# A change to a kernel

A Trainium2 kernel in raw Bass. Each change is traced through the code before it is run; then its result is given, and at the end why.

## The inputs

From the reference program:

~~~python
kernel_name = 'mk_adaln_ffn_d1_seqx_r8_f2ea4c'
~~~

The reference program's inputs, by name, type and shape:

~~~text
x: float32 [32, 32, 256]
itok_B_0_6: int32 [32]
L0_cond_W: float32 [256, 256]
L0_cond_A: float32 [8, 16, 256]
L0_cond_Bm: float32 [8, 256, 16]
L0_cond_scalings: float32 [8]
L0_ffn_w_gate: float32 [8, 256]
L0_ffn_w1: float32 [8, 704, 256]
L0_ffn_w2: float32 [8, 256, 704]
L0_ffn_w3: float32 [8, 704, 256]
~~~

## The kernel

This version passes the check below. Parts that the changes do not touch are left out, as marked.

~~~python
from contextlib import ExitStack
import concourse.bass as bass
from concourse import mybir
P = 128
TOKENS = 1024
DIM = 256
KC = DIM // P
HALF = 512
HALVES = TOKENS // HALF
BATCH, SEQ = 32, 32
ADAPTERS, RANK = 8, 16
EXPERTS = 8
HIDDEN = 704
FULL = HIDDEN // P
TAIL = HIDDEN - FULL * P
TILES = TOKENS // P
PAIRS = EXPERTS // 2
TOP = 2
IN_HALF = TILES // HALVES
ITEM_COLS = 2 * KC * P
TAILS_AT = FULL * ITEM_COLS
DOWN_AT = TAILS_AT + KC * 2 * TAIL
W_COLS = DOWN_AT + FULL * DIM
STACK_AT = W_COLS
HI_COLS = W_COLS + DIM
SLOT_COLS = HI_COLS + W_COLS
RING = 4
RING_SHIFT = 2
PIECES = [slice(0, 2 * ITEM_COLS), slice(2 * ITEM_COLS, DOWN_AT), slice(DOWN_AT, W_COLS)]
HI_PIECES = [PIECES[0], PIECES[1], slice(DOWN_AT, HI_COLS)]
RAW_LOADS = [16, 16, 48]
PK_A = 0
PK_W = PK_A + KC * P
PK_B = PK_W + KC * DIM
PK_G = PK_B + DIM
PK_S = PK_G + KC * EXPERTS
PK_COLS = PK_S + 1
SLOTS = (TOP * TOKENS + EXPERTS * (P - 1)) // P
STEPS = 3
ITEMS = SLOTS * STEPS
WIDTH = [4 * P, 4 * P, 3 * P]
UNITS = [2 * P, 2 * P, P + TAIL]
CHOICES = TOP * TILES
SELECTED = 1
GU_BANKS = 4
HBUFS = 3
WARM_UP = 11
DIRECT = 2
SENT = SLOTS - DIRECT
PER_WORD = 6
WORDS = (SLOTS + 1) // PER_WORD
BITS = 4
GATHERED = 3
EARLY_SENDS = 5
LATE_SLOTS = (1, GATHERED + 1)
FIRST_TILES = 4
LOADED = [(GATHERED + 1, 6), (6, 10), (10, 14), (14, SLOTS)]
SCATTERED = {4: (0, 2), 5: (2, 4), 6: (4, 5), 7: (5, 7)}
PACE = 42
SHARES_AT = ITEMS - 22
SHARE_PARTS = 6
SHARES_BEHIND = 12
STAGED = 1
STAGED_LOW = 3
Q_IN = 128.0
LUT_MIN = -128.0
EXP_POLY = [1.2659316303564871e-11, 9.735014572243017e-09, 6.169693278934574e-06,
            0.0031588352285325527, 1.2130615711212158, 310.5437927246094, 39749.59375]
KEY_OFFSET = 8.0 * (1 - LUT_MIN / 2)
ROUND_SIGNED = 1.5 * 2.0 ** 23
ROUND_POSITIVE = 2.0 ** 23
ALU = mybir.AluOpType
ACT = mybir.ActivationFunctionType
# ... lines 74 to 79 left out
AX_X = mybir.AxisListType.X
def moe_kernel(nc, x_dram, pack_dram, idx_dram, w_dram, wtail_dram, comb_dram, out_dram):
    c_dram = nc.dram_tensor("cond_rows", (TOKENS, DIM), F32, kind="Internal").ap()
    xs_dram = nc.dram_tensor("slot_rows", (SLOTS * P, DIM), F32, kind="Internal").ap()
    y_dram = nc.dram_tensor("expert_rows", (TOP * TOKENS + SLOTS * P, DIM), F32, kind="Internal").ap()
    share_dram = nc.dram_tensor("shares", (P * TOP * TILES, 1), F32, kind="Internal").ap()
    with ExitStack() as ctx:
        def sb(name, shape, dt=F32):
            return ctx.enter_context(nc.sbuf_tensor(name, shape, dt))
        def ps(name):
            return ctx.enter_context(nc.psum_tensor(name, [P, HALF], F32))
        def sem(name):
            return ctx.enter_context(nc.semaphore(name))
        zeros = sb("zeros", [P, P], F32R)
        ident = sb("ident", [P, P])
        before = sb("before", [P, P], F16)
# ... lines 96 to 121 left out
        pos = sb("pos", [P, CHOICES], U16)
        pos_i = sb("pos_i", [P, CHOICES], U32)
        row_of = sb("row_of", [P, CHOICES], U16)
        slot_of = sb("slot_of", [P, CHOICES], U16)
        hot_r = sb("hot_r", [P, P, CHOICES], F16)
        hot_s = sb("hot_s", [P, SLOTS + 1, CHOICES], F16)
        tok_s = sb("tok_s", [P, SLOTS + 1, CHOICES], F16)
        src_i = sb("src_i", [P, SLOTS + 1], U32)
        code = sb("code", [P, SLOTS + 1])
        second = sb("second", [P, SLOTS + 1])
        token = sb("token", [P, SLOTS + 1])
        spare = sb("spare", [P, SLOTS + 1])
        dst_i = sb("dst_i", [P, SLOTS + 1], U32)
        weight = sb("weight", [P, CHOICES])
        weight_sum = sb("weight_sum", [P, TILES])
        share_at = sb("share_at", [P, DIRECT], U32)
        share = sb("share", [P, DIRECT])
        place = sb("place", [P, DIRECT])
        idx = sb("idx", [P, BATCH], I32)
        idx_f = sb("idx_f", [P, BATCH])
        adapter_i = sb("adapter_i", [P, 1], I32)
        adapter_f = sb("adapter_f", [P, 1])
        adapter_mask = sb("adapter_mask", [P, BATCH])
        rows = sb("rows", [P, SLOTS, DIM])
        xs_hi = [sb(f"xs_hi{i}", [P, KC * P], F32R) for i in range(2)]
        xs_lo = [sb(f"xs_lo{i}", [P, KC * P], F32R) for i in range(2)]
        sg = [sb(f"sg{i}", [P, 2 * P]) for i in range(2)]
        hid = [sb(f"hid{i}", [P, 2 * P]) for i in range(HBUFS)]
        h_hi = [sb(f"h_hi{i}", [P, 2 * P], F32R) for i in range(HBUFS)]
        h_lo = [sb(f"h_lo{i}", [P, 2 * P], F32R) for i in range(HBUFS)]
        raw_low_tail = sb("raw_low_tail", [P, DIM])
        raw = sb("raw", [P, HI_COLS])
        stage = rows[:, SLOTS - HI_COLS // DIM:, :].rearrange("p s d -> p (s d)")
        with ExitStack() as early:
            def sb_early(name, shape, dt=F32):
                return early.enter_context(nc.sbuf_tensor(name, shape, dt))
            x = sb_early("x", [P, KC, TOKENS])
            x_hi = sb_early("x_hi", [P, KC, TOKENS], F32R)
            x_lo = sb_early("x_lo", [P, KC, TOKENS], F32R)
            pack = sb_early("pack", [P, PK_COLS])
            pk_hi = sb_early("pk_hi", [P, PK_G], F32R)
            pk_lo = sb_early("pk_lo", [P, PK_G], F32R)
            xa = [sb_early(f"xa{i}", [P, HALF]) for i in range(HALVES)]
            c_rows = sb_early("c_rows", [P, TILES, DIM])
            w_t = sb_early("w_t", [P, KC, KC, P])
            b_t = sb_early("b_t", [P, KC, P])
            xa_hi = [sb_early(f"xa_hi{i}", [P, HALF], F32R) for i in range(HALVES)]
            xa_lo = [sb_early(f"xa_lo{i}", [P, HALF], F32R) for i in range(HALVES)]
            g_both = sb_early("g_both", [P, KC + 1, P], F32R)
            logits = sb_early("logits", [P, TOKENS])
        with ExitStack() as under:
            at_low = ((STAGED_LOW + RING_SHIFT) % RING) * SLOT_COLS + HI_COLS
            under.enter_context(nc.sbuf_tensor("under_raw_low", [P, at_low], F32))
            raw_low = under.enter_context(nc.sbuf_tensor("raw_low", [P, W_COLS], F32))
        w_all = sb("w_all", [P, RING * SLOT_COLS], F32R)
        y_back = rows[:, 0:TOP * TILES, :].rearrange("p (k t) d -> p k t d", k=TOP)
        picks = logits[:, :].rearrange("p (t r) -> p t r", r=P)
        x_back = raw[:, 0:KC * TOKENS].rearrange("p (c t) -> p c t", c=KC)
        out_sb = raw[:, KC * TOKENS:2 * KC * TOKENS].rearrange("p (c t) -> p c t", c=KC)
        here = ((EXPERTS // 2 + RING_SHIFT) % RING) * SLOT_COLS
        hot_out = w_all[:, here:here + DIRECT * TOKENS].rearrange("p (l t) -> p l t", l=DIRECT)
        here += DIRECT * TOKENS
        y_hi = w_all[:, here:here + DIRECT * DIM].rearrange("p (l d) -> p l d", l=DIRECT)
        here += DIRECT * DIM
        y_lo = w_all[:, here:here + DIRECT * DIM].rearrange("p (l d) -> p l d", l=DIRECT)
        tokens = iota_r[:, 0:TOKENS // CHOICES, :].rearrange("p a b -> p (a b)")
        gu = [ps(f"gu{i}") for i in range(GU_BANKS)]
        ht = [ps(f"ht{i}") for i in range(2)]
        ya = ps("ya")
        xt = ps("xt")
        x_in = [sem(f"x_in{i}") for i in range(3)]
        pack_a_in = sem("pack_a_in")
        pack_in = sem("pack_in")
        idx_in = sem("idx_in")
        raw_in = [sem(f"raw_in{k}") for k in range(len(PIECES))]
        pool_step = sem("pool_step")
        zeros_ready = sem("zeros_ready")
        consts_ready = sem("consts_ready")
        pk_hi_ready = sem("pk_hi_ready")
        pk_lo_ready = sem("pk_lo_ready")
        x_hi_ready = sem("x_hi_ready")
        x_lo_ready = sem("x_lo_ready")
# ... lines 204 to 266 left out
        def tok_of(h):
            return slice(h * HALF, (h + 1) * HALF)
        def as_f32(ap):
            return ap.bitcast(F32)
        def ring_at(e):
            return ((e + RING_SHIFT) % RING) * SLOT_COLS
        def hi_part(e, cols):
            return w_all[:, ring_at(e) + cols.start:ring_at(e) + cols.stop]
        def lo_part(e, cols):
            return w_all[:, ring_at(e) + HI_COLS + cols.start:ring_at(e) + HI_COLS + cols.stop]
        def stack_part(e, part):
            return w_all[part, ring_at(e) + STACK_AT:ring_at(e) + STACK_AT + DIM]
        def from_raw(e):
            return stage if e == STAGED else raw_low if e == STAGED_LOW else raw
        def raw_tail(e, part=slice(0, P)):
            return raw_low_tail[part, :] if e == STAGED_LOW else from_raw(e)[part, W_COLS:HI_COLS]
        def landed_of(e):
            return stage_in if e == STAGED else raw_low_in if e == STAGED_LOW else raw_in
        def in_raw_before(e):
            return 0 if e == STAGED + 1 else STAGED_LOW - 1 if e == STAGED_LOW + 1 else e - 1
        def turn_of(e):
            return 0 if e in (STAGED, STAGED_LOW) else e - (e > STAGED) - (e > STAGED_LOW)
        def turned_at(s):
            return 2 if s + 1 in LATE_SLOTS else 1
        LOW_HALF = slice(0, TAIL)
        def step_of(i):
            return i // STEPS, i % STEPS
        c_bank = [gu[t // 2][:, (t % 2) * DIM:(t % 2 + 1) * DIM] for t in range(TILES)]
        g_at = ya[:, 256:256 + (KC + 1) * EXPERTS]
        logits_at = [ya[:, :], xt[:, :]]
# ... lines 297 to 301 left out
        def _(sp):
# ... lines 303 to 305 left out
            def raw_weights(e):
                landed = landed_of(e)
                for k, cols in enumerate(PIECES):
                    if turn_of(e) and k < 2:
                        sp.wait_ge(raw_free[k], turn_of(e))
                    elif turn_of(e):
                        sp.wait_ge(w_ready, in_raw_before(e) + 1)
                    if e == STAGED + 1 and k == 1:
                        sp.wait_ge(rows_in[1], 16)
                    sp.dma_start(from_raw(e)[:, cols], w_dram[e, :, cols]).then_inc(landed[k], 16)
                for half in range(2):
                    sp.dma_start(raw_tail(e, slice(half * TAIL, (half + 1) * TAIL)),
                                 wtail_dram[e // 2, (e % 2) * TAIL:(e % 2 + 1) * TAIL, :]).then_inc(landed[2], 16)
            raw_weights(0)
# ... lines 320 to 327 left out
            def slot_rows(g):
                first, stop = LOADED[g]
                sp.dma_start(rows[:, first:stop, :],
                             xs_dram[first * P:stop * P, :].rearrange("(s p) d -> p s d", p=P)).then_inc(loaded[g], 16)
# ... lines 332 to 355 left out
        def _(pool):
# ... lines 357 to 373 left out
            nc.gpsimd.iota(iota_r[:, :, :], [[1, P], [0, CHOICES]], base=0, channel_multiplier=0,
                           allow_small_or_imprecise_dtypes=True)
            nc.gpsimd.iota(iota_s[:, :, :], [[1, SLOTS + 1], [0, CHOICES]], base=0, channel_multiplier=0,
                           allow_small_or_imprecise_dtypes=True)
            nc.gpsimd.iota(row_no[:, :], [[1, P]], base=1, channel_multiplier=0,
                           allow_small_or_imprecise_dtypes=True)
            nc.gpsimd.iota(token_id[:, :], [[TOKENS, TOP], [HALF, HALVES], [1, IN_HALF]], base=1,
                           channel_multiplier=IN_HALF,
                           allow_small_or_imprecise_dtypes=True)
            nc.gpsimd.iota(spare_row[:, :], [[P, SLOTS + 1]], base=TOP * TOKENS + 1, channel_multiplier=1,
                           allow_small_or_imprecise_dtypes=True)
            for i in range(PER_WORD):
                nc.gpsimd.memset(digits[:, :].rearrange("p (w i) -> p w i", i=PER_WORD)[:, :, i:i + 1],
                                 float(1 << (BITS * i)))
            nc.gpsimd.iota(slot_no[:, :, :], [[1, SLOTS + 1], [0, EXPERTS]], base=0, channel_multiplier=0,
                           allow_small_or_imprecise_dtypes=True).then_inc(consts_ready, 1)
            def gather(s):
                nc.gpsimd.indirect_dma_start(
                    out=rows[:, s, :], out_offset=None, in_=c_dram[:, :],
                    in_offset=bass.IndirectOffsetOnAxis(ap=src_i[:, s:s + 1], axis=0)).then_inc(rows_in[s], 16)
            def low(e, k):
                cols = PIECES[k]
                return nc.gpsimd.tensor_tensor(lo_part(e, cols), from_raw(e)[:, cols], as_f32(hi_part(e, cols)),
                                               ALU.subtract)
            def tail_low(e):
                stack = stack_part(e, LOW_HALF)
                return nc.gpsimd.tensor_tensor(stack, raw_tail(e, LOW_HALF), as_f32(stack), ALU.subtract)
            def send(n):
                t, k = n // TOP, n % TOP
                j = k * TILES + t
                pool.wait_ge(c_out, t // 2 + 1)
                nc.gpsimd.indirect_dma_start(
                    out=xs_dram[:, :], out_offset=bass.IndirectOffsetOnAxis(ap=pos_i[:, j:j + 1], axis=0),
                    in_=c_rows[:, t, :], in_offset=None).then_inc(c_sent[t // FIRST_TILES], 16)
# ... lines 408 to 417 left out
            def scatter(s):
                pool.wait_ge(dst_ready, 1)
                pool.wait_ge(rows_zeroed, 16)
                pool.wait_ge(y_out, s + 1)
                nc.gpsimd.indirect_dma_start(
                    out=y_dram[:, :], out_offset=bass.IndirectOffsetOnAxis(ap=dst_i[:, s:s + 1], axis=0),
                    in_=rows[:, s, :], in_offset=None).then_inc(scattered, 16)
            def beside_piece(e, k):
                if e in SCATTERED and SCATTERED[e][0] + k < SCATTERED[e][1]:
                    scatter(SCATTERED[e][0] + k)
            pool.wait_ge(w_ready, 2)
            for e in (2, 3):
                for k in range(len(PIECES)):
                    pool.wait_ge(whi_ready, len(PIECES) * e + k + 1)
                    ins = low(e, k)
                    if k < 2 and from_raw(e) is raw:
                        ins.then_inc(raw_free[k], 1)
                tail_low(e).then_inc(w_ready, 1)
# ... lines 436 to 442 left out
                def high(k):
                    pool.wait_ge(raw_in[k], RAW_LOADS[k] * (turn_of(e) + 1))
                    nc.gpsimd.tensor_copy(hi_part(e, HI_PIECES[k]), raw[:, HI_PIECES[k]]).then_inc(whi_step, 1)
# ... lines 446 to 457 left out
            nc.gpsimd.iota(tokens, [[HALF, HALVES], [1, IN_HALF], [IN_HALF, P]], base=0, channel_multiplier=0,
                           allow_small_or_imprecise_dtypes=True).then_inc(pool_step, 1)
            for s in range(SCATTERED[EXPERTS - 1][1], SENT):
                pool.wait_ge(hid_done, s + PACE)
# ... lines 462 to 474 left out
        def _(act):
            act.dma_start(pack[:, 0:PK_W], pack_dram[:, 0:PK_W]).then_inc(pack_a_in, 16)
            act.dma_start(pack[:, PK_W:], pack_dram[:, PK_W:]).then_inc(pack_in, 16)
            act.dma_start(idx[:, :], idx_dram[:, :]).then_inc(idx_in, 16)
            nc.scalar.preload_act_table(ACT.Silu)
            def copy(out, in_):
                return nc.scalar.activation(out, in_, ACT.Copy)
            def expert_hi(e, k):
                act.wait_ge(landed_of(e)[k], RAW_LOADS[k] * (turn_of(e) + 1))
                if k == 2 and e == STAGED_LOW:
                    copy(hi_part(e, PIECES[k]), from_raw(e)[:, PIECES[k]])
                    copy(stack_part(e, slice(0, P)), raw_tail(e)).then_inc(whi_ready, 1)
                else:
                    copy(hi_part(e, HI_PIECES[k]), from_raw(e)[:, HI_PIECES[k]]).then_inc(whi_ready, 1)
            def c_copy(b):
                act.wait_ge(c_done, b + 1)
                copy(c_rows[:, 2 * b:2 * b + 2, :].rearrange("p t d -> p (t d)"), gu[b][:, :]).then_inc(c_out, 1)
                act.wait_ge(c_out, b + 1)
                h, at = 2 * b // IN_HALF, 2 * b % IN_HALF
                act.dma_start(c_dram.rearrange("(h p t) d -> p h t d", h=HALVES, p=P)[:, h, at:at + 2, :],
                              c_rows[:, 2 * b:2 * b + 2, :]).then_inc(c_stored, 16)
            act.wait_ge(pack_a_in, 16)
            copy(pk_hi[:, 0:PK_W], pack[:, 0:PK_W]).then_inc(pk_hi_ready, 1)
            for kc in range(KC):
                act.wait_ge(x_in[kc], 16)
                copy(x_hi[:, kc, 0:HALF], x[:, kc, 0:HALF]).then_inc(x_hi_ready, 1)
            act.wait_ge(x_in[2], 16)
            copy(x_hi[:, :, HALF:], x[:, :, HALF:]).then_inc(x_hi_ready, 1)
            act.wait_ge(turned, 1)
            copy(w_t[:, :, :, :].rearrange("p a b c -> p (a b c)"), xt[:, :]).then_inc(turned_out, 1)
            act.wait_ge(turned, 2)
            copy(b_t[:, :, :].rearrange("p a b -> p (a b)"), gu[3][:, 0:DIM]).then_inc(turned_out, 1)
            act.wait_ge(xa_masked, 1)
            copy(xa_hi[0][:, :], xa[0][:, :]).then_inc(xa_hi_ready, 1)
            expert_hi(0, 0)
            act.wait_ge(g_done, 1)
            act.wait_ge(zeros_ready, 2)
            copy(g_both[:, :, 0:EXPERTS], g_at.rearrange("p (c e) -> p c e", e=EXPERTS)).then_inc(g_hi_ready, 1)
            act.wait_ge(xa_masked, 2)
            copy(xa_hi[1][:, :], xa[1][:, :]).then_inc(xa_hi_ready, 1)
            act.wait_ge(pack_in, 16)
            copy(pk_hi[:, PK_W:], pack[:, PK_W:PK_G]).then_inc(pk_hi_ready, 1)
            for h in range(HALVES):
                act.wait_ge(logits_made, h + 1)
                copy(logits[:, tok_of(h)], logits_at[h]).then_inc(logits_out, 1)
            expert_hi(0, 1)
            c_copy(0)
            c_copy(1)
            expert_hi(0, 2)
            expert_hi(1, 0)
            c_copy(2)
            c_copy(3)
            expert_hi(1, 1)
            expert_hi(1, 2)
            def silu(i):
                s, j = step_of(i)
                act.wait_ge(gu_done, i + 1)
                bank = gu[i % GU_BANKS]
                if j < 2:
                    nc.scalar.activation(sg[i % 2][:, :].rearrange("p (a b) -> p a b", b=P),
                                         bank[:, :].rearrange("p (a k b) -> p a k b", k=2, b=P)[:, :, 0, :],
                                         ACT.Silu).then_inc(silu_done, 1)
                else:
                    nc.scalar.activation(sg[i % 2][:, 0:P], bank[:, 0:P], ACT.Silu)
                    nc.scalar.activation(sg[i % 2][:, P:P + TAIL], bank[:, 2 * P:2 * P + TAIL],
                                         ACT.Silu).then_inc(silu_done, 1)
            def slot_hi(s):
                act.wait_ge(xt_done, s + 1)
                copy(xs_hi[s % 2][:, :], xt[:, 0:DIM]).then_inc(xs_hi_ready, 1)
            def hidden_hi(i):
                act.wait_ge(ht_done, i + 1)
                copy(h_hi[i % HBUFS][:, :], ht[i % 2][:, 0:2 * P]).then_inc(h_hi_ready, 1)
            def scale_first(b):
                act.wait_ge(y_in[2 * b // IN_HALF], 16 * TOP)
                for t in (2 * b, 2 * b + 1):
                    nc.scalar.activation(y_back[:, 0, t, :], y_back[:, 0, t, :], ACT.Copy,
                                         scale=weight[:, t:t + 1]).then_inc(y1_scaled, 1)
            def direct_hi(s):
                act.wait_ge(down_done, STEPS * (s + 1))
                act.wait_ge(share_in, 16 * DIRECT)
                nc.scalar.activation(y_hi[:, s - SENT, :], ya[:, 0:DIM], ACT.Copy,
                                     scale=share[:, s - SENT:s - SENT + 1]).then_inc(y_hi_ready, 1)
            slot_hi(0)
            for i in range(ITEMS + 1):
                s, j = step_of(i)
                if i < ITEMS:
                    silu(i)
                if j == turned_at(s) and s + 1 < SLOTS:
                    slot_hi(s + 1)
                if i == ITEMS:
# ... lines 565 to 570 left out
                if 6 <= i < 9:
                    if i > 6:
                        act.wait_ge(c_sent[i - 7], 16 * TOP * FIRST_TILES)
                    expert_hi(3, i - 6)
                if i == SHARES_AT + SHARE_PARTS:
                    act.wait_ge(weight_ready, 1)
                    for k in range(TOP):
                        act.dma_start(share_dram[k * TOKENS:(k + 1) * TOKENS, :].rearrange(
                            "(h p t) o -> p h (t o)", h=HALVES, p=P),
                            weight[:, k * TILES:(k + 1) * TILES].rearrange("p (h t) -> p h t", h=HALVES)
                        ).then_inc(share_out, 16)
                if j == 1 and SENT <= s - 1:
                    direct_hi(s - 1)
            scale_first(2)
# ... lines 585 to 587 left out
        def _(dve):
            steps = [0]
            def chain(ins):
                steps[0] += 1
                ins.then_inc(dve_step, 1)
                dve.wait_ge(dve_step, steps[0])
            def beside(ins):
                steps[0] += 1
                ins.then_inc(dve_step, 1)
            def pk_lo_part(cols, count):
                dve.wait_ge(pk_hi_ready, count)
                nc.vector.tensor_tensor(pk_lo[:, cols], pack[:, cols], as_f32(pk_hi[:, cols]),
                                        ALU.subtract).then_inc(pk_lo_ready, 1)
            def x_lo_part(kc, tok, count):
                dve.wait_ge(x_hi_ready, count)
                nc.vector.tensor_tensor(x_lo[:, kc, tok], x[:, kc, tok], as_f32(x_hi[:, kc, tok]),
                                        ALU.subtract).then_inc(x_lo_ready, 1)
            nb = HALF // SEQ
            def mask_part(h):
                dve.wait_ge(xa_done, h + 1)
                nc.vector.tensor_tensor(
                    xa[h][:, :].rearrange("p (b s) -> p b s", s=SEQ),
                    ht[h][:, :].rearrange("p (b s) -> p b s", s=SEQ),
                    adapter_mask[:, h * nb:(h + 1) * nb].unsqueeze(2).broadcast_to([P, nb, SEQ]),
                    ALU.mult).then_inc(xa_masked, 1)
            def xa_lo_part(h):
                dve.wait_ge(xa_hi_ready, h + 1)
                nc.vector.tensor_tensor(xa_lo[h][:, :], xa[h][:, :], as_f32(xa_hi[h][:, :]),
                                        ALU.subtract).then_inc(xa_lo_ready, 1)
            def first_lo(half):
                cols = slice(half * ITEM_COLS, (half + 1) * ITEM_COLS)
                dve.wait_ge(whi_ready, 1)
                return nc.vector.tensor_tensor(lo_part(0, cols), raw[:, cols], as_f32(hi_part(0, cols)), ALU.subtract)
            pk_lo_part(slice(0, PK_W), 1)
            for kc in range(KC):
                x_lo_part(kc, slice(0, HALF), kc + 1)
            dve.wait_ge(consts_ready, 1)
            chain(nc.vector.tensor_scalar(adapter_i[:, :], adapter_i[:, :], 4, None, ALU.arith_shift_right))
            beside(nc.vector.tensor_copy(adapter_f[:, :], adapter_i[:, :]))
            dve.wait_ge(idx_in, 16)
            chain(nc.vector.tensor_copy(idx_f[:, :], idx[:, :]))
            dve.wait_ge(pack_in, 16)
            chain(nc.vector.tensor_scalar(adapter_mask[:, :], idx_f[:, :], adapter_f[:, :],
                                          pack[:, PK_S:PK_S + 1], ALU.is_equal, ALU.mult))
            mask_part(0)
            x_lo_part(slice(0, KC), slice(HALF, TOKENS), KC + 1)
            xa_lo_part(0)
            dve.wait_ge(g_hi_ready, 1)
            nc.vector.tensor_tensor(g_both[:, :, EXPERTS:2 * EXPERTS], g_at.rearrange("p (c e) -> p c e", e=EXPERTS),
                                    as_f32(g_both[:, :, 0:EXPERTS]), ALU.subtract).then_inc(g_lo_ready, 1)
            mask_part(1)
            first_lo(0)
            xa_lo_part(1)
            pk_lo_part(slice(PK_W, PK_G), 2)
            first_lo(1).then_inc(raw_free[0], 1)
            def full(i):
                return rt[:, i, :]
            def by_tile(ap):
                return ap.rearrange("p (t e) -> p t e", e=EXPERTS)
            def spread(i):
                return rs[:, i, :].unsqueeze(2).broadcast_to([P, TILES, EXPERTS])
            z, key, other, poly, extra = range(5)
            most, key_1, key_2, total = range(4)
            dve.wait_ge(logits_done, 1)
            chain(nc.vector.tensor_reduce(
                by_tile(full(z)),
                turned_logits.rearrange("p (t s e) -> p t e s", s=2, e=EXPERTS), AX_X, ALU.add))
            chain(nc.vector.tensor_scalar(full(z), full(z), Q_IN, ROUND_SIGNED, ALU.mult, ALU.add))
            chain(nc.vector.tensor_reduce(rs[:, most, :], by_tile(full(z)), AX_X, ALU.max))
            chain(nc.vector.tensor_tensor(by_tile(full(z)), by_tile(full(z)), spread(most), ALU.subtract))
            chain(nc.vector.tensor_scalar(full(z), full(z), LUT_MIN, -LUT_MIN / 2, ALU.max, ALU.add))
            dve.wait_ge(consts_ready, 2)
            chain(nc.vector.scalar_tensor_tensor(full(key), full(z), float(EXPERTS), tie[:, :], ALU.mult, ALU.add))
            chain(nc.vector.tensor_reduce(rs[:, key_1, :], by_tile(full(key)), AX_X, ALU.max))
            chain(nc.vector.tensor_tensor(by_tile(full(other)), by_tile(full(key)), spread(key_1), ALU.is_lt))
            chain(nc.vector.tensor_tensor(full(other), full(other), full(key), ALU.mult))
            chain(nc.vector.tensor_reduce(rs[:, key_2, :], by_tile(full(other)), AX_X, ALU.max))
            nc.vector.tensor_tensor(picked[:, 0:TILES, :], by_tile(full(key)), spread(key_2),
                                    ALU.is_ge).then_inc(picked_ready, 1)
            beside(nc.vector.tensor_tensor(by_tile(mask[:, 0, :]), by_tile(full(key)), spread(key_1), ALU.is_equal))
            chain(nc.vector.tensor_tensor(by_tile(mask[:, 1, :]), by_tile(full(key)), spread(key_2), ALU.is_equal))
            dve.wait_ge(ranks_done, 1)
            chain(nc.vector.scalar_tensor_tensor(first_pos[:, :], by_tile(ranks[:, 0:rank_cols])[:, :, 0], 1.0,
                                                 picked[:, 0:TILES, 0], ALU.add, ALU.mult))
            nc.vector.tensor_tensor(picks, row_no[:, :].unsqueeze(1).broadcast_to([P, TILES, P]),
                                    first_pos[:, :].unsqueeze(2).broadcast_to([P, TILES, P]),
                                    ALU.is_equal).then_inc(picks_ready, 1)
            chain(nc.vector.tensor_scalar(filled[:, :], ranks[:, rank_cols:rank_cols + EXPERTS], 1.0 / P,
                                          (P - 1.0) / (2 * P), ALU.mult, ALU.add))
            chain(nc.vector.tensor_scalar(filled[:, :], filled[:, :], ROUND_POSITIVE, ROUND_POSITIVE,
                                          ALU.add, ALU.subtract))
            chain(nc.vector.scalar_tensor_tensor(
                based[:, :, :], filled[:, :].unsqueeze(1).broadcast_to([P, EXPERTS, EXPERTS]), 1.0,
                lower[:, :, :], ALU.max, ALU.mult))
# ... lines 682 to 714 left out
            def tokens_of_rows():
                dve.wait_ge(src_done, 1)
                chain(nc.vector.tensor_copy(code[:, :], ht[1][:, 0:SLOTS + 1]))
                chain(nc.vector.tensor_scalar(second[:, :], code[:, :], TOKENS + 0.5, float(TOKENS),
                                              ALU.is_gt, ALU.mult))
                chain(nc.vector.scalar_tensor_tensor(token[:, :], code[:, :], 1.0, second[:, :],
                                                     ALU.max, ALU.subtract))
                nc.vector.tensor_scalar(src_i[:, :], token[:, :], 1.0, None, ALU.subtract).then_inc(src_ready, 1)
            def destinations():
                chain(nc.vector.scalar_tensor_tensor(spare[:, :], code[:, :], 0.0, spare_row[:, :],
                                                     ALU.is_equal, ALU.mult))
                nc.vector.scalar_tensor_tensor(dst_i[:, :], code[:, :], 1.0, spare[:, :],
                                               ALU.subtract, ALU.add).then_inc(dst_ready, 1)
                last = slice(SENT, SLOTS)
                beside(nc.vector.scalar_tensor_tensor(place[:, :], code[:, last], 1.0, second[:, last],
                                                      ALU.subtract, ALU.subtract))
                nc.vector.tensor_scalar(share_at[:, :], code[:, last], 1.0, 1.0,
                                        ALU.max, ALU.subtract).then_inc(share_at_ready, 1)
            def expert_lo(e, k):
                cols = PIECES[k]
                dve.wait_ge(whi_ready, len(PIECES) * e + k + 1)
                return nc.vector.tensor_tensor(lo_part(e, cols), from_raw(e)[:, cols], as_f32(hi_part(e, cols)),
                                               ALU.subtract)
            parts = [slice(0, 512), slice(512, 1024), slice(1024, 1536), slice(1536, 2048), slice(2048, DOWN_AT)]
            def second_lo(n):
                dve.wait_ge(whi_ready, len(PIECES) * STAGED + (1 if n < 2 else 2))
                return nc.vector.tensor_tensor(lo_part(STAGED, parts[n]), stage[:, parts[n]],
                                               as_f32(hi_part(STAGED, parts[n])), ALU.subtract)
            def expert_tail_lo(e):
                stack = stack_part(e, LOW_HALF)
                return nc.vector.tensor_tensor(stack, raw_tail(e, LOW_HALF), as_f32(stack), ALU.subtract)
            def slot_lo(s):
                dve.wait_ge(xs_hi_ready, s + 1)
                nc.vector.tensor_tensor(xs_lo[s % 2][:, :], xt[:, 0:DIM],
                                        as_f32(xs_hi[s % 2][:, :]), ALU.subtract).then_inc(xs_lo_ready, 1)
# ... lines 750 to 765 left out
            def hidden_lo(i):
                dve.wait_ge(h_hi_ready, i + 1)
                nc.vector.tensor_tensor(h_lo[i % HBUFS][:, :], ht[i % 2][:, 0:2 * P], as_f32(h_hi[i % HBUFS][:, :]),
                                        ALU.subtract).then_inc(h_lo_ready, 1)
            def slot_out(s):
                if s < SENT:
                    dve.wait_ge(down_done, STEPS * (s + 1))
                    nc.vector.tensor_copy(rows[:, s, :], ya[:, 0:DIM]).then_inc(y_out, 1)
                else:
                    dve.wait_ge(y_hi_ready, s - SENT + 1)
                    nc.vector.scalar_tensor_tensor(y_lo[:, s - SENT, :], ya[:, 0:DIM],
                                                   share[:, s - SENT:s - SENT + 1], as_f32(y_hi[:, s - SENT, :]),
                                                   ALU.mult, ALU.subtract).then_inc(y_out, 1)
            def mix(b):
                for t in (2 * b, 2 * b + 1):
                    dve.wait_ge(y1_scaled, t + 1)
                    nc.vector.scalar_tensor_tensor(y_back[:, 1, t, :], y_back[:, 1, t, :],
                                                   weight[:, TILES + t:TILES + t + 1], y_back[:, 0, t, :],
                                                   ALU.mult, ALU.add).then_inc(mixed, 1)
# ... lines 785 to 823 left out
            for i in range(ITEMS + 2):
# ... lines 825 to 829 left out
                if i == 5:
                    destinations()
                if j == turned_at(s) and s + 1 < SLOTS:
                    slot_lo(s + 1)
                if i == ITEMS:
# ... lines 835 to 844 left out
                if i == 3:
                    expert_lo(1, 2)
                    expert_tail_lo(1).then_inc(w_ready, 1)
                if i >= 4 and j == 1:
                    slot_out(s - 1)
                if SHARES_AT <= i < SHARES_AT + SHARE_PARTS:
# ... lines 851 to 861 left out
        def _(pe):
            wide_zeros = zeros[:, :].unsqueeze(1).broadcast_to([P, HALF // P, P])
            pe.wait_ge(zeros_ready, 1)
            for _ in range(WARM_UP):
                nc.tensor.matmul(ya[:, :], zeros[:, :], wide_zeros, start=True, stop=True)
            def small(at, width, kc_step, kc):
                cols = slice(at + kc * kc_step, at + kc * kc_step + width)
                return pk_hi[:, cols], pk_lo[:, cols]
            def adapters_hi(h):
                tok = tok_of(h)
                for kc in range(KC):
                    w_h, w_l = small(PK_A, P, P, kc)
                    pe.wait_ge(x_hi_ready, kc + 1 if h == 0 else KC + 1)
                    if h == kc == 0:
                        pe.wait_ge(pk_hi_ready, 1)
                    nc.tensor.matmul(ht[h][:, :], w_h, x_hi[:, kc, tok], start=kc == 0, stop=False)
                    if h == kc == 0:
                        pe.wait_ge(pk_lo_ready, 1)
                    nc.tensor.matmul(ht[h][:, :], w_l, x_hi[:, kc, tok], start=False, stop=False)
            def adapters_lo(h):
                tok = tok_of(h)
                for kc in range(KC):
                    pe.wait_ge(x_lo_ready, kc + 1 if h == 0 else KC + 1)
                    last = nc.tensor.matmul(ht[h][:, :], small(PK_A, P, P, kc)[0], x_lo[:, kc, tok],
                                            start=False, stop=kc == KC - 1)
                last.then_inc(xa_done, 1)
            def turn_small():
                pe.wait_ge(consts_ready, 1)
                pe.wait_ge(pack_in, 16)
                for oc in range(KC):
                    for kc in range(KC):
                        at = PK_W + kc * DIM + oc * P
                        last = nc.tensor.transpose(xt[:, (oc * KC + kc) * P:(oc * KC + kc + 1) * P],
                                                   pack[:, at:at + P], ident[:, :])
                last.then_inc(turned, 1)
                for oc in range(KC):
                    last = nc.tensor.transpose(gu[3][:, oc * P:(oc + 1) * P],
                                               pack[:, PK_B + oc * P:PK_B + (oc + 1) * P], ident[:, :])
                last.then_inc(turned, 1)
            def router_of_x():
                pe.wait_ge(turned_out, 2)
                for c in range(KC + 1):
                    for oc in range(KC):
                        w_c = w_t[:, oc, c, :] if c < KC else b_t[:, oc, :]
                        last = nc.tensor.matmul(g_at[:, c * EXPERTS:(c + 1) * EXPERTS], w_c,
                                                pack[:, PK_G + oc * EXPERTS:PK_G + (oc + 1) * EXPERTS],
                                                start=oc == 0, stop=oc == KC - 1, skip_group_check=True)
                last.then_inc(g_done, 1)
            def base(t):
                tok = slice(t * P, (t + 1) * P)
                for kc in range(KC):
                    w_h, w_l = small(PK_W, DIM, DIM, kc)
                    for n, (v, w) in enumerate(((x_hi, w_h), (x_hi, w_l), (x_lo, w_h))):
                        nc.tensor.matmul(c_bank[t], v[:, kc, tok], w, start=t % 2 == 0 and kc == n == 0, stop=False,
                                         skip_group_check=True)
            def low_rank(t):
                h, at = t // (TILES // HALVES), t % (TILES // HALVES)
                tok = slice(at * P, (at + 1) * P)
                w_h, w_l = small(PK_B, DIM, 0, 0)
                nc.tensor.matmul(c_bank[t], xa_hi[h][:, tok], w_h, start=False, stop=False, skip_group_check=True)
                nc.tensor.matmul(c_bank[t], xa_hi[h][:, tok], w_l, start=False, stop=False, skip_group_check=True)
                return nc.tensor.matmul(c_bank[t], xa_lo[h][:, tok], w_h, start=False, stop=t % 2 == 1,
                                        skip_group_check=True)
            def logits_of_x(h):
                for kc in range(KC):
                    for n, v in enumerate((x_hi, x_lo)):
                        nc.tensor.matmul(logits_at[h], g_both[:, kc, :], v[:, kc, tok_of(h)],
                                         start=kc == n == 0, stop=False)
            def logits_of_xa(h):
                nc.tensor.matmul(logits_at[h], g_both[:, KC, :], xa_hi[h][:, :], start=False, stop=False)
                return nc.tensor.matmul(logits_at[h], g_both[:, KC, :], xa_lo[h][:, :], start=False, stop=True)
            def turn_logits(h):
                pe.wait_ge(logits_out, h + 1)
                for t in range(h * TILES // HALVES, (h + 1) * TILES // HALVES):
                    last = nc.tensor.transpose(turned_logits[:, 2 * EXPERTS * t:2 * EXPERTS * (t + 1)],
                                               logits[0:2 * EXPERTS, t * P:(t + 1) * P],
                                               ident[0:2 * EXPERTS, 0:2 * EXPERTS])
                return last
            adapters_hi(0)
            adapters_lo(0)
            turn_small()
            adapters_hi(1)
            router_of_x()
            adapters_lo(1)
            pe.wait_ge(g_lo_ready, 1)
            for h in range(HALVES):
                logits_of_x(h)
            for h in range(HALVES):
                pe.wait_ge(xa_lo_ready, h + 1)
                logits_of_xa(h).then_inc(logits_made, 1)
            turn_logits(0)
            turn_logits(1).then_inc(logits_done, 1)
            def conditioned(b):
                for t in (2 * b, 2 * b + 1):
                    base(t)
                for t in (2 * b, 2 * b + 1):
                    last = low_rank(t)
                last.then_inc(c_done, 1)
            pe.wait_ge(pk_lo_ready, 2)
            conditioned(0)
            base(2)
            pe.wait_ge(consts_ready, 2)
            pe.wait_ge(picked_ready, 1)
            nc.tensor.matmul(ranks[:, 0:rank_cols], before[:, :], picked[:, 0:TILES, :].rearrange("p t e -> p (t e)"),
                             start=True, stop=False, skip_group_check=True)
            for d in range(1, TILES + 1):
                cols = (TILES + 1 - d) * EXPERTS
                last = nc.tensor.matmul(ranks[:, d * EXPERTS:(TILES + 1) * EXPERTS], ones[:, :],
                                        picked[:, 0:TILES + 1 - d, :].rearrange("p t e -> p (t e)")[:, 0:cols],
                                        start=False, stop=d == TILES, skip_group_check=True)
            last.then_inc(ranks_done, 1)
            base(3)
            low_rank(2)
            low_rank(3).then_inc(c_done, 1)
            conditioned(2)
            conditioned(3)
            pe.wait_ge(picks_ready, 1)
            for kc in range(KC):
                for t in range(TILES):
                    pe.wait_ge(c_out, t // 2 + 1)
                    last = nc.tensor.matmul(xt[:, kc * P:(kc + 1) * P], c_rows[:, t, kc * P:(kc + 1) * P],
                                            picks[:, t, :], start=t == 0, stop=t == TILES - 1)
            last.then_inc(xt_done, 1)
            pe.wait_ge(hot_ready, 1)
            for j in range(CHOICES):
                last = nc.tensor.matmul(ht[1][:, 0:SLOTS + 1], hot_r[:, :, j], tok_s[:, :, j],
                                        start=j == 0, stop=j == CHOICES - 1)
            last.then_inc(src_done, 1)
            def turn_slot(s):
                if s <= GATHERED:
                    pe.wait_ge(rows_in[s], 16)
                for g, (first, _) in enumerate(LOADED):
                    if s == first:
                        pe.wait_ge(loaded[g], 16)
                for kc in range(KC):
                    last = nc.tensor.transpose(xt[:, kc * P:(kc + 1) * P], rows[:, s, kc * P:(kc + 1) * P], ident[:, :])
                last.then_inc(xt_done, 1)
            def moving(at, offset, count):
                cols = w_all[:, bass.ds(at + offset, count * 2 * P)]
                return cols.rearrange("p (a b) -> p a b", b=2 * P)[:, :, 0:P]
            def gate_up(i, at):
# ... lines 1003 to 1011 left out
                for kc in range(KC):
                    for part in (HI_COLS, 0):
                        nc.tensor.matmul(out, stay_hi[:, kc * P:(kc + 1) * P], moving(at, part + first + kc * P, n),
                                         start=kc == 0 and part == HI_COLS, stop=False)
                if j == 1 and (s == 0 or (s + 1) % PER_WORD == 0) and s + 1 < SLOTS:
                    word[(s + 1) // PER_WORD] = load_word((s + 1) // PER_WORD)
                if j == 2 and s + 1 < SLOTS:
                    at_of[s + 1] = slot_code(s + 1)
                if j == 0:
                    pe.wait_ge(xs_lo_ready, s + 1)
                for kc in range(KC):
                    last = nc.tensor.matmul(out, stay_lo[:, kc * P:(kc + 1) * P], moving(at, first + kc * P, n),
                                            start=False, stop=kc == KC - 1)
                last.then_inc(gu_done, 1)
            def turn_hidden(i):
                pe.wait_ge(hid_done, i + 1)
                for q in range(2):
                    last = nc.tensor.transpose(ht[i % 2][:, q * P:(q + 1) * P], hid[i % HBUFS][:, q * P:(q + 1) * P],
                                               ident[:, :])
                last.then_inc(ht_done, 1)
            def down(i, at):
                s, j = step_of(i)
                pe.wait_ge(h_lo_ready, i + 1)
                if s and j == 0:
                    pe.wait_ge(y_out, s)
                out = ya[:, 0:DIM]
                for q in range(2):
                    stay_hi = h_hi[i % HBUFS][:, q * P:(q + 1) * P]
                    stay_lo = h_lo[i % HBUFS][:, q * P:(q + 1) * P]
                    if j == 2 and q == 1:
                        w_stack = w_all[:, bass.ds(at + STACK_AT, DIM)]
                        nc.tensor.matmul(out, stay_hi, w_stack, start=False, stop=False)
                        last = nc.tensor.matmul(out, stay_lo, w_stack, start=False, stop=True)
                    else:
                        cols = DOWN_AT + (2 * j + q) * DIM
                        w_h = w_all[:, bass.ds(at + cols, DIM)]
                        w_l = w_all[:, bass.ds(at + HI_COLS + cols, DIM)]
                        nc.tensor.matmul(out, stay_hi, w_l, start=j == q == 0, stop=False)
                        nc.tensor.matmul(out, stay_hi, w_h, start=False, stop=False)
                        last = nc.tensor.matmul(out, stay_lo, w_h, start=False, stop=False)
                last.then_inc(down_done, 1)
            def load_word(w):
                if w == 0:
                    pe.wait_ge(slots_ready, 1)
                return nc.tensor.value_load(words[0:1, w:w + 1], min_val=0, max_val=(1 << (BITS * PER_WORD)) - 1)
            def slot_code(s):
                code = pe.snap((word[s // PER_WORD] >> (BITS * (s % PER_WORD))) & ((1 << BITS) - 1))
                return code, pe.snap(((code + (RING_SHIFT - 1)) & (RING - 1)) * SLOT_COLS)
            def join_part(b, l, part, first=False, last=False):
                h, c = b // KC, b % KC
                return nc.tensor.matmul(gu[b][:, :], part[:, l, c * P:(c + 1) * P], hot_out[:, l, tok_of(h)],
                                        start=first, stop=last, skip_group_check=True)
            def join(b, l, first=False):
                join_part(b, l, y_hi, first=first)
                join_part(b, l, y_lo)
            def turn_sent(t):
                pe.wait_ge(mixed, t + 1)
                for c in range(KC):
                    b = t // (TILES // HALVES) * KC + c
                    at = t % (TILES // HALVES) * P
                    last = nc.tensor.matmul(gu[b][:, at:at + P], y_back[:, 1, t, c * P:(c + 1) * P], ident[:, :],
                                            is_transpose=True, start=False, stop=False, skip_group_check=True)
                    if t == TILES - 1:
                        last.then_inc(joined, 1)
            word = {}
            at_of = {0: (1, ring_at(0))}
            for i in range(ITEMS + 2):
                s, j = step_of(i)
                if i < ITEMS:
# ... lines 1081 to 1084 left out
                    gate_up(i, at_of[s][1])
                if j == turned_at(s) and s + 1 < SLOTS:
                    turn_slot(s + 1)
                if i == ITEMS:
                    pe.wait_ge(places_ready, DIRECT)
                    pe.wait_ge(y_out, SENT + 1)
                    for b in range(1, KC * HALVES):
                        join(b, 0, first=True)
                if 1 <= i <= ITEMS:
                    turn_hidden(i - 1)
                if j == 2 and 0 < s < SLOTS - 1:
                    pe.wait_ge(w_ready, at_of[s + 1][0])
                if i == ITEMS + 1:
                    join(0, 0, first=True)
                if i >= 2:
                    if i == 2:
# ... lines 1101 to 1110 left out
            for b in range(KC):
                join_part(b, DIRECT - 1, y_lo, last=True).then_inc(joined, 1)
            for b in range(KC, KC * HALVES):
                join_part(b, DIRECT - 1, y_hi)
# ... lines 1115 to 1117 left out
def kernel(**inputs):
# ... lines 1119 to 1121 left out
    def chunked(a):
        return a.reshape(KC, P, *a.shape[1:]).swapaxes(0, 1)
    x = np.asarray(inputs["x"]).reshape(TOKENS, DIM)
    scal = np.repeat(np.asarray(inputs["L0_cond_scalings"]), RANK).reshape(P, 1)
    pack = np.concatenate([
        chunked(np.asarray(inputs["L0_cond_A"]).reshape(ADAPTERS * RANK, DIM).T).reshape(P, KC * P),
        chunked(np.asarray(inputs["L0_cond_W"]).T).reshape(P, KC * DIM),
# ... lines 1129 to 1140 left out
    arrays = {
        "x_t": chunked(x.T),
        "small_weights": pack,
        "adapter_of_batch": np.broadcast_to(np.asarray(inputs["itok_B_0_6"]), (P, BATCH)),
        "expert_weights": np.concatenate([full, tails, dn_full], axis=2),
        "tail_down_weights": dn[:, body:].reshape(PAIRS, P, DIM),
    }
    arrays = {k: np.ascontiguousarray(v) for k, v in arrays.items()}
    nc = bacc.Bacc("TRN2", target_bir_lowering=False, num_devices=1)
    args = [nc.dram_tensor(k, v.shape, mybir.dt.from_np(v.dtype), kind="ExternalInput").ap()
            for k, v in arrays.items()]
    comb_dram = nc.dram_tensor("combine_t", (EXPERTS, TOKENS), F32, kind="Internal").ap()
    out = nc.dram_tensor("out_t", (P, KC, TOKENS), F32, kind="ExternalOutput").ap()
# ... lines 1154 to 1157 left out
~~~

## The check

Each version is built for the chip and then run in the instruction-level simulator with its race detector on. The run must end, and the outputs must be finite and agree with the reference within bounds. A version can fail by a data race, a semaphore race, a deadlock, NaN or inf, wrong values, a read of memory that it has not written, or a refusal by the build. The simulator fills memory that was never written with NaN and refuses most reads of bytes that still belong to an earlier tile.

## Change 1, to the kernel above

~~~diff
--- before.py
+++ after.py
@@ -159,8 +159,8 @@
             x_hi = sb_early("x_hi", [P, KC, TOKENS], F32R)
             x_lo = sb_early("x_lo", [P, KC, TOKENS], F32R)
             pack = sb_early("pack", [P, PK_COLS])
-            pk_hi = sb_early("pk_hi", [P, PK_G], F32R)
-            pk_lo = sb_early("pk_lo", [P, PK_G], F32R)
+            pk_hi = sb_early("pk_hi", [P, PK_W], F32R)
+            pk_lo = sb_early("pk_lo", [P, PK_W], F32R)
             xa = [sb_early(f"xa{i}", [P, HALF]) for i in range(HALVES)]
             c_rows = sb_early("c_rows", [P, TILES, DIM])
             w_t = sb_early("w_t", [P, KC, KC, P])
@@ -512,8 +512,6 @@
             copy(g_both[:, :, 0:EXPERTS], g_at.rearrange("p (c e) -> p c e", e=EXPERTS)).then_inc(g_hi_ready, 1)
             act.wait_ge(xa_masked, 2)
             copy(xa_hi[1][:, :], xa[1][:, :]).then_inc(xa_hi_ready, 1)
-            act.wait_ge(pack_in, 16)
-            copy(pk_hi[:, PK_W:], pack[:, PK_W:PK_G]).then_inc(pk_hi_ready, 1)
             for h in range(HALVES):
                 act.wait_ge(logits_made, h + 1)
                 copy(logits[:, tok_of(h)], logits_at[h]).then_inc(logits_out, 1)
@@ -638,7 +636,6 @@
             mask_part(1)
             first_lo(0)
             xa_lo_part(1)
-            pk_lo_part(slice(PK_W, PK_G), 2)
             first_lo(1).then_inc(raw_free[0], 1)
             def full(i):
                 return rt[:, i, :]
@@ -910,17 +907,12 @@
             def base(t):
                 tok = slice(t * P, (t + 1) * P)
                 for kc in range(KC):
-                    w_h, w_l = small(PK_W, DIM, DIM, kc)
-                    for n, (v, w) in enumerate(((x_hi, w_h), (x_hi, w_l), (x_lo, w_h))):
-                        nc.tensor.matmul(c_bank[t], v[:, kc, tok], w, start=t % 2 == 0 and kc == n == 0, stop=False,
-                                         skip_group_check=True)
+                    nc.tensor.matmul(c_bank[t], x[:, kc, tok], pack[:, PK_W + kc * DIM:PK_W + (kc + 1) * DIM],
+                                     start=t % 2 == 0 and kc == 0, stop=False, skip_group_check=True)
             def low_rank(t):
                 h, at = t // (TILES // HALVES), t % (TILES // HALVES)
                 tok = slice(at * P, (at + 1) * P)
-                w_h, w_l = small(PK_B, DIM, 0, 0)
-                nc.tensor.matmul(c_bank[t], xa_hi[h][:, tok], w_h, start=False, stop=False, skip_group_check=True)
-                nc.tensor.matmul(c_bank[t], xa_hi[h][:, tok], w_l, start=False, stop=False, skip_group_check=True)
-                return nc.tensor.matmul(c_bank[t], xa_lo[h][:, tok], w_h, start=False, stop=t % 2 == 1,
+                return nc.tensor.matmul(c_bank[t], xa[h][:, tok], pack[:, PK_B:PK_B + DIM], start=False, stop=t % 2 == 1,
                                         skip_group_check=True)
             def logits_of_x(h):
                 for kc in range(KC):
@@ -957,7 +949,6 @@
                 for t in (2 * b, 2 * b + 1):
                     last = low_rank(t)
                 last.then_inc(c_done, 1)
-            pe.wait_ge(pk_lo_ready, 2)
             conditioned(0)
             base(2)
             pe.wait_ge(consts_ready, 2)
~~~

### Trace

1. The diff, hunk by hunk.
 - `pk_hi` and `pk_lo` shrink from `PK_G` to `PK_W` columns, moving the early buffers declared after them.
 - ACT loses its wait on `pack_in` and its second `pk_hi` copy, the second `pk_hi_ready` increment.
 - DVE loses `pk_lo_part(slice(PK_W, PK_G), 2)`, which waited for `pk_hi_ready` 2 and made `pk_lo_ready` 2.
 - `base` issues one matmul per kc from `x` and `pack` into `c_bank[t]`, halves of `gu[t // 2]`.
 - `low_rank` issues one matmul from `xa[h]` and `pack[:, PK_B:...]`.
 - PE loses `pe.wait_ge(pk_lo_ready, 2)`.

2. The remaining semaphore counts. PE's printed wait on `pk_hi_ready` is 1, and on `pk_lo_ready` is 1, both in `adapters_hi` at `h == kc == 0`. ACT still makes the first by copying columns 0 to PK_W, and DVE the second through `pk_lo_part(slice(0, PK_W), 1)`. The value 2 is no longer asked for in any printed line. No starved wait appears.

3. Column bounds of the smaller buffers. PK_W = 256. `small(PK_A, P, P, kc)` reads 0:128 and 128:256, so both fit. The uses at PK_W and PK_B are gone. In bounds.

4. Are the new PE operands written first? `pack`: `turn_small` has `pe.wait_ge(pack_in, 16)` on PE before `conditioned(0)`, and the two pieces of `pack` meet at PK_W; columns from PK_W on are the `pack_in` DMA. `x`: PE passed `x_hi_ready` 3 in `adapters_hi(1)`, made by ACT copies issued after `x_in[0..2]`. `xa[h]`: `logits_of_xa(h)` follows `pe.wait_ge(xa_lo_ready, h + 1)`; that subtraction waits on `xa_hi_ready`, whose ACT copy waits on `xa_masked`. All three reads follow their writers.

5. Operand legality and bank state. `x`, `xa` and `pack` are declared with the default F32 in SBUF, both operands of each matmul alike. Shapes are [128,128] against [128,256], giving 256 columns in a bank. For bank b, t = 2b and kc = 0 uses `start`, which by the Trainium skill's PSUM page clears the whole bank's written bits; t = 2b+1 starts on clear bits and overwrites its own columns. `stop` falls on odd t's `low_rank`. For bank 3 the earlier transposes are copied out before `turned_out` 2, on which `router_of_x` waits. No numeric fault appears.

6. The moved addresses. `early` is closed before `w_all` is allocated, so `w_all` begins where `x` began. In 4-byte words: ITEM_COLS = 512, DOWN_AT = 2560 + 256 = 2816, W_COLS = 2816 + 1280 = 4096, HI_COLS = 4352, SLOT_COLS = 8448. `ring_at(2)` = 0, `ring_at(3)` = 8448, `ring_at(0)` = 16896, `ring_at(1)` = 25344. `raw_low` begins at 8448 + 4352 = 12800 and ends at 16896.
 Old early layout (alignment adds at most small gaps): x 0, x_hi 2048, x_lo 4096, pack 6144 (1041 words), pk_hi 7185, pk_lo 8209, xa 9233, c_rows 10257–12305, w_t to 12817, b_t to 13073, xa_hi to 14097, xa_lo to 15121, g_both to 15505, logits to 16529.
 New: pk_hi 7185, pk_lo 7441, xa 7697–8721, c_rows 8721–10769, w_t to 11281, b_t to 11537, xa_hi to 12561, xa_lo to 13585, g_both to 13969, logits to 14993.

7. Does `raw_low` meet a new live buffer? Formerly it covered the end of w_t through logits; now it covers part of xa_lo, g_both and logits, a subset. Nothing new arises there.

8. Does expert 2 in words 0–8448 meet anything new? Its low piece 2 is 4352 + 2816 = 7168 to 8448, now over most of `xa`. The last PE read of `xa` is in `conditioned(3)`. Pool starts `low(2, ...)` after `w_ready` 2, whose increment for expert 1 is printed on DVE at i == 3, after slot work that passed `xt_done` from later PE instructions. That overlap closes.

9. Expert 3's high part and `c_rows`. ACT runs `expert_hi(3, i - 6)` for i = 6, 7, 8:
 `if i > 6: act.wait_ge(c_sent[i - 7], 16 * TOP * FIRST_TILES)`.
 HI pieces in words: k=0 8448–9472, k=1 9472–11264, k=2 11264–12800.
 - Old layout: tiles 0–3 of `c_rows` were 10257–11281, tiles 4–7 11281–12305. Piece 0 touched no tile, piece 1 touched only tiles 0–3 (`c_sent[0]`), piece 2 reached tiles 3–7 (`c_sent[1]`). The waits fit exactly.
 - New layout: tiles 0–3 are 8721–9745, tiles 4–7 9745–10769. Piece 0 writes over tiles 0, 1 and nearly all of tile 2, with no `c_sent` wait. Piece 1 writes tiles 2 to 7 having waited only for `c_sent[0]`, 128; tiles 4–7 belong to `c_sent[1]`.
 Alignment gaps of a few words cannot undo overlaps of hundreds.

10. Is something else ordering the sends before those writes? `send(n)` reads `c_rows[:, t, :]` by an indirect DMA from Pool and signals only `c_sent[t // FIRST_TILES]`. At i = 6 ACT has passed `silu(6)`, hence gate/up of slot 2, which depends on `rows_in[2]`. Slots 1 to 3 are gathered from `c_dram`, not from the sent rows, so their data does not depend on the sends. For the sends issued behind those gathers, issue order on Pool's queue gives no completion: the Trainium skill's DMA page takes the full completion semaphore as the sign that a DMA has landed. The first slot needing sent rows is 4, and `turned_at(3)` = 2 puts its turn at i = 11, after both writes.

11. One remaining path is `act.wait_ge(landed_of(3)[0], 16)`, i.e. the `raw_low` load on SP. The SP lines deciding what it waits for are left out, as are ACT lines 565–570. `raw_low` never overlapped `c_rows` in the old layout, so that load needed no `c_sent` wait on its account; and explicit ACT waits at i = 7 and 8 would be needless were both sends already covered there. No printed line closes the overlap.

12. Forecast. The arithmetic, counts and new operands hold. The shrink slides `c_rows` down by 1536 words beneath pieces 0 and 1 of expert 3, whose waits were fitted to the old place. ACT writes at i = 6 and 7 while Pool's sends may still be reading `c_rows`, which the race detector should report as an unordered write against a DMA read. Corrupted rows would rank behind that, as they depend on timing.

Verdict before the run: it fails with a data race (chance of passing: 10 in 100).

### Result

The version read memory that it had not written, or went out of bounds.

~~~text
RuntimeError: Attempt to read data for sbuf tensor c_rows (id: 84) accessed memory that's potentially conflicting with
  - w_all (line 88, 
~~~

## Trying a fix

Step 9 found this: `c_rows` slid by 1536 words under expert 3's high pieces in `w_all`, the two tensors of the message, which is cut after "(line 88,". The repair must return `c_rows` to where the `c_sent` waits cover it; restoring both widths adds no new wait.

~~~diff
--- before.py
+++ after.py
@@ -160,6 +160,6 @@
             x_lo = sb_early("x_lo", [P, KC, TOKENS], F32R)
             pack = sb_early("pack", [P, PK_COLS])
-            pk_hi = sb_early("pk_hi", [P, PK_W], F32R)
-            pk_lo = sb_early("pk_lo", [P, PK_W], F32R)
+            pk_hi = sb_early("pk_hi", [P, PK_G], F32R)
+            pk_lo = sb_early("pk_lo", [P, PK_G], F32R)
             xa = [sb_early(f"xa{i}", [P, HALF]) for i in range(HALVES)]
             c_rows = sb_early("c_rows", [P, TILES, DIM])
~~~

Every early buffer returns to its old address, so piece 0 misses `c_rows` and the waits before pieces 1 and 2 fit again. The direct F32 matmuls stay. Their new late reads of `x`, `pack` and `xa` are the remaining risk. ACT reaches expert 2's high part likely after `c_copy(3)`, hence after all four `c_done` increments, and Pool's low parts wait for `w_ready` 2. The early space total is the old one. Chance of passing: 90 in 100.

The patched version passed the check.

The pass confirms that restoring the old addresses removes the refused read; the patched version was not run on a chip. It cures the fault, adds no order, and keeps the direct F32 matmuls. It gives up the shrink: 768 columns in each of `pk_hi` and `pk_lo` stay allocated without use. The forecast's "likely after `c_copy(3)`" guessed at left-out lines, and the pass does not prove that placement. That the repair "must return `c_rows`" was too strong: waits for `c_sent[0]` before piece 0 and for `c_sent[1]` before piece 1 would also put those writes after the sends. That was not tried.

## Why change 1 failed

The deciding rule, that the simulator refuses most reads of bytes that still hold another tensor's data, comes from the check and the message. Before the change, piece 0 reached no tile, and the `c_sent` waits covered the tiles under pieces 1 and 2. The reading instruction is likely `send`.

On a chip (not run) nothing printed holds the write back, and the DMA page gives only the completion semaphore as order, so sent rows could be overwritten.

The trace in hindsight. Steps 6 and 9 to 11 reached the cause, and their addresses recount correctly. Step 12 chose the wrong class: "which the race detector should report as an unordered write against a DMA read". It assumed that the race detector would speak first.

The check as printed also refuses most reads of bytes that still belong to an earlier tile, and the message applies this between two tensors. If the write of `w_all` comes first, a `send` still outstanding reads through the old name and is itself the refused access. The trace never weighed this ownership rule against the race.

Step 12's "may still be reading" also covered only a read in progress, not one that starts after the write. The patched version passed with the old widths, as steps 6 and 9 would lead one to expect. Step 8 weighed only `xa` under expert 2. PE's new late reads of `x` and `pack` there were first named with the fix, and the lines that place expert 2's high part are left out.

To carry over. When a buffer in a closed allocation scope changes size, recompute where every later buffer of that scope falls under the tensor that reuses the space, and check that waits order each overwriting piece after every earlier access to the bytes it covers. Between two tensor names, consider a refused read of another's bytes as well as a race.
